# A change to a kernel

A Trainium2 kernel in raw Bass. Each change is traced through the code before it is run; then its result is given, and at the end why.

## The inputs

From the reference program:

~~~python
kernel_name = 'mk_sandwich_d2_jaxref_r8_917bb6'
~~~

The reference program's inputs, by name, type and shape:

~~~text
L0_attn_x: float32 [2, 1024, 256]
L0_attn_wq_codes: float32 [256, 2048]
L0_attn_wq_scales: float32 [8, 2048]
L0_attn_bq: float32 [2048]
L0_attn_wk_codes: float32 [256, 2048]
L0_attn_wk_scales: float32 [8, 2048]
L0_attn_bk: float32 [2048]
L0_attn_wv_codes: float32 [256, 2048]
L0_attn_wv_scales: float32 [8, 2048]
L0_attn_bv: float32 [2048]
L0_attn_wo_codes: float32 [2048, 256]
L0_attn_wo_scales: float32 [64, 256]
L0_attn_bo: float32 [256]
L0_ffn_gate_w: float32 [704, 256]
L0_ffn_up_w: float32 [704, 256]
L0_ffn_down_w: float32 [256, 704]
L0_ffn_gate_s: float32 [704]
L0_ffn_up_s: float32 [704]
L0_ffn_down_s: float32 [256]
L1_attn_w_attn: float32 [256, 768]
L1_attn_b_attn: float32 [768]
L1_attn_w_proj: float32 [256, 256]
L1_attn_b_proj: float32 [256]
L1_ffn_gate_w: float32 [16, 256]
L1_ffn_Wg: float32 [16, 256, 128]
L1_ffn_Wu: float32 [16, 256, 128]
L1_ffn_Wd: float32 [16, 128, 256]
L1_ffn_sWg: float32 [256, 256]
L1_ffn_sWu: float32 [256, 256]
L1_ffn_sWd: float32 [256, 256]
~~~

## The kernel

This version passes the check below. Parts that the changes do not touch are left out, as marked.

~~~python
import itertools
from contextlib import ExitStack
import concourse.bass as bass
from concourse import mybir
F32 = mybir.dt.float32
F32R = mybir.dt.float32r
F16 = mybir.dt.float16
BF16 = mybir.dt.bfloat16
ALU = mybir.AluOpType
ACT = mybir.ActivationFunctionType
AX = mybir.AxisListType
P = 128
BATCH, SEQ, C = 2, 1024, 256
TOK = BATCH * SEQ
TT = TOK // P
KC = C // P
NB = 512
GT = NB // P
# ... lines 19 to 30 left out
    def __init__(self, sem, base=0):
        self.sem, self.base, self.n = sem, base, 0
# ... lines 33 to 42 left out
class Stage:
# ... lines 44 to 47 left out
    def halves(self, n, shape):
        return [self.sb(f"{n}_{h}", shape, F32R) for h in ("hi", "lo")]
    def sem(self, n):
        return self.ctx.enter_context(self.nc.semaphore(f"{self.name}_{n}"))
# ... lines 52 to 57 left out
    for kt in range(KC):
# ... lines 59 to 87 left out
class Norm:
    groups = TT // GT
    EARLIER, LATER = slice(0, GT // 2), slice(GT // 2, GT)
    sizes = dict(stats=TT * 6, mean_var=TT * 2, power=GT, veps=TT, neg_mean=TT, rstd=TT, offset=TT)
    def __init__(self, nc, ctx, k, name, *, x=None, load=False, out=None, bank=0, room, ahead=0):
        self.nc, self.k, self.x, self.load, self.out, self.bank = nc, k, x, load or x is None, out, bank
        self.ahead, self.meanwhile = ahead, nothing
        self.done = dict(gpsimd=ahead, scalar=ahead, vector=ahead)
        self.scalings = 0
        self.lag = 0 if x is None else 2
        st = Stage(nc, ctx, name)
        small, at = {}, 0
        for n, size in self.sizes.items():
            small[n] = room[:, at:at + size]
            at += size
        self.stats = small["stats"].rearrange("p (t n) -> p t n", t=TT)
        self.mean_var = small["mean_var"].rearrange("p (t n) -> p t n", t=TT)
# ... lines 105 to 110 stand in the diff
        if out is None:
            self.x_stats, self.x_ready, self.x_normed = (st.sem(n) for n in ("x_stats", "x_ready", "x_normed"))
            self.turned, self.hi_done, self.lo_done = (st.sem(n) for n in ("turned", "hi_done", "lo_done"))
        else:
            self.stored = st.sem("stored")
        if x is not None:
            self.x_final = st.sem("x_final")
        self.link = Count(self.own)
    def tiles(self, g):
        return range(g * GT, (g + 1) * GT)
    def part(self, a, g):
        return a[:, g * GT:(g + 1) * GT, :]
# ... lines 123 to 128 stand in the diff
                self.load_x(sp, g)
        if self.out is not None:
            rows = self.out.rearrange("(g t p) c -> g p t c", t=GT, p=P)
            for g in range(self.groups - 1):
                sp.wait_ge(self.x_final, g + 1)
                sp.dma_start(rows[g], self.part(self.x, g)).then_inc(self.stored, 16)
            for n, tiles in enumerate((self.LATER, self.EARLIER)):
                sp.wait_ge(self.x_final, self.groups + n)
                sp.dma_start(rows[self.groups - 1][:, tiles, :], self.part(self.x, self.groups - 1)[:, tiles, :]).then_inc(self.stored, 16)
# ... lines 138 to 140 left out
    def scale_and_offset(self, pool, g, stats, ready):
        n = self.scalings
        self.scalings += 1
        cols = slice(g * GT, (g + 1) * GT)
        pool.wait_ge(stats, g + 1)
        mean, var = (self.mean_var[:, cols, which] for which in range(2))
# ... lines 147 to 152 left out
    def early_gpsimd(self, pool, g):
        if self.x is not None:
# ... lines 155 to 157 left out
    def scale_x(self, pool, g):
        if self.out is None:
            self.scale_and_offset(pool, g, self.x_stats, self.x_ready)
# ... lines 161 to 163 left out
    def gpsimd(self, pool):
        if not self.done["gpsimd"]:
            self.prepare(pool)
        for g in range(self.done["gpsimd"], self.groups):
# ... lines 168 to 170 left out
    def statistics(self, dve, src, g, ready, parts=range(3)):
        nc, link = self.nc, self.link
        tiles = list(self.tiles(g))
        for part in parts:
            if part < 2:
                for t in tiles[part * GT // 2:(part + 1) * GT // 2]:
                    link.inc(nc.vector.bn_stats(self.stats[:, t, :], src[:, t, :]))
            else:
                link.wait(dve)
                for t in tiles:
                    ins = nc.vector.bn_aggr(self.mean_var[:, t, :], self.stats[:, t, :])
                ins.then_inc(ready, 1)
    def normalise(self, src, g, done, of=slice(0, GT)):
        for t in self.tiles(g)[of]:
            ins = self.nc.scalar.activation(self.k.acc[:, t, :], src[:, t, :], ACT.Identity, bias=self.offset[:, t:t + 1],
                                            scale=self.rstd[:, t:t + 1])
        ins.then_inc(done, 1)
    def add(self, dve, g):
        if self.x is None:
            dve.wait_ge(self.loaded[g], 16)
        elif self.load and g == self.groups - 1:
            dve.wait_ge(self.loaded[1], 16)
        elif self.load:
            dve.wait_ge(self.loaded[0], 16 * max(self.ahead, g + 1))
        if self.x is not None:
            dve.wait_ge(self.acc_normed, g + 1)
            x = self.part(self.x, g)
            self.nc.vector.tensor_tensor(x, x, self.part(self.k.acc, g), ALU.add).then_inc(self.x_final, 1)
    def piece(self, dve, what, g, part):
        if what == "acc":
            self.statistics(dve, self.k.acc, g, self.acc_stats, (part,))
        elif what == "x":
            dve.wait_ge(self.x_final, g + 1)
            self.statistics(dve, self.x, g, self.x_stats, (part,))
        else:
            dve.wait_ge(self.acc_normed, g + 1)
            tiles = slice(part * GT // 2, (part + 1) * GT // 2)
            x = self.part(self.x, g)[:, tiles, :]
            ins = self.nc.vector.tensor_tensor(x, x, self.part(self.k.acc, g)[:, tiles, :], ALU.add)
            if part:
                ins.then_inc(self.x_final, 1)
    def stats_x(self, dve, g):
        if self.out is None:
            if self.x is not None:
                dve.wait_ge(self.x_final, g + 1)
            self.statistics(dve, self.k.acc if self.x is None else self.x, g, self.x_stats)
    def add_up(self, dve, g):
        self.add(dve, g)
        self.stats_x(dve, g)
    def stats_acc(self, dve, g):
        self.statistics(dve, self.k.acc, g, self.acc_stats)
    def scale_acc(self, pool, g):
        self.scale_and_offset(pool, g, self.acc_stats, self.acc_ready)
    def normalise_acc(self, act, g):
        act.wait_ge(self.acc_ready, g + 1)
        self.normalise(self.k.acc, g, self.acc_normed)
    def early_vector(self, dve, g):
        if self.x is not None:
            self.stats_acc(dve, g)
        if g >= self.ahead + self.lag:
            self.add_up(dve, g - self.lag)
    def early_scalar(self, act, g):
        if self.x is not None:
# ... lines 234 to 236 left out
    def add_gpsimd(self, pool, g):
        pool.wait_ge(self.acc_normed, g + 1)
        x = self.part(self.x, g)
        self.nc.gpsimd.tensor_tensor(x, x, self.part(self.k.acc, g), ALU.add).then_inc(self.x_final, 1)
# ... lines 241 to 244 left out
    def finish_vector(self, dve):
# ... lines 246 to 257 left out
        nc.vector.tensor_tensor(x, x, self.part(self.k.acc, g)[:, self.EARLIER, :], ALU.add).then_inc(self.x_final, 1)
# ... lines 259 to 270 left out
    def banks(self, g):
        return self.k.psum[:, self.bank + g % 2 * KC:self.bank + (g % 2 + 1) * KC, :]
    def columns(self, half, g, kts):
        return self.k.xT[half][:, kts, g * NB:(g + 1) * NB]
    def turn(self, pe, g, banks, kts=range(KC)):
        pe.wait_ge(self.x_normed, g + 1)
        for n, kt in enumerate(kts):
            for j, t in enumerate(self.tiles(g)):
                ins = self.nc.tensor.transpose(banks[:, n, j * P:(j + 1) * P],
                                               self.k.acc[:, t, kt * P:(kt + 1) * P], self.k.ident[:])
        return ins
    def take_hi(self, act, g, banks, kts=range(KC)):
        self.nc.scalar.activation(self.columns(0, g, slice(kts[0], kts[-1] + 1)), banks, ACT.Copy).then_inc(self.hi_done, len(kts))
    def take_turned(self, act, g):
        act.wait_ge(self.turned, g + 1)
        self.take_hi(act, g, self.banks(g))
    def take_lo(self, dve, g, banks, kts=range(KC)):
        dve.wait_ge(self.hi_done, g * KC + kts[-1] + 1)
        cols = slice(kts[0], kts[-1] + 1)
        self.nc.vector.tensor_tensor(self.columns(1, g, cols), banks, self.columns(0, g, cols).bitcast(F32),
                                     ALU.subtract).then_inc(self.lo_done, len(kts))
    def tensor(self, pe):
        if self.out is None:
            for g in range(self.groups):
# ... lines 295 to 298 left out
                self.turn(pe, g, self.banks(g)).then_inc(self.turned, 1)
# ... lines 300 to 327 left out
HP = 2
WO = HP * C
ST = SEQ // P
QG = ST // GT
BATCH_GROUPS = TT // GT // BATCH
def attention0_stage(nc, k, name, ins, after, mlp):
    scale = float(D0) ** -0.5
    passes = H0 // HP
    nq = KC * HP * D0
# ... lines 337 to 348 left out
    SCALE_Q, MULTIPLY = 10, {12: 0, 13: 1, 18: 2, 28: 3}
# ... lines 350 to 389 left out
        for part in range(2):
# ... lines 391 to 393 left out
    def uses_of(m, slot):
        found = []
        for kind, unit, per_pass in (("qk", qk_unit(slot), QK), ("out", out_unit(m, slot), OUTS), ("v", v_unit(m, slot), V)):
            if unit is not None and there(m, unit, per_pass):
# ... lines 398 to 416 left out
        at = ring_place(m, kind, unit) - 2
# ... lines 418 to 421 left out
    with ExitStack() as ctx:
        st = Stage(nc, ctx, name)
        staged = k.x[:].rearrange("p t c -> p (t c)")
        qk_codes_in, qk_scales_in, v_in, wo_in = (staged[:, n * 2 * nq:(n + 1) * 2 * nq] for n in range(4))
        codes = [qk_codes_in[:, 0:nq], qk_codes_in[:, nq:], v_in[:, 0:nq], wo_in[:, 0:nq]]
        scales = [qk_scales_in[:, 0:nq], qk_scales_in[:, nq:], v_in[:, nq:], wo_in[:, nq:]]
# ... lines 428 to 440 left out
        norm = Norm(nc, ctx, k, "norm0", room=v_whole[:, ST - 2:, :].rearrange("p t d -> p (t d)"))
# ... lines 442 to 449 left out
        def sem(n):
            own_sems.append(nc.alloc_semaphore(f"{name}_{n}"))
            return own_sems[-1]
# ... lines 453 to 457 left out
            sem(n) for n in ("multiplied", "w_hi_done", "wo_hi_done", "scale_set", "split"))
        qk_full, qk_hi_done, qk_done = (sem(n) for n in ("qk_full", "qk_hi_done", "qk_done"))
        v_full, v_taken, v_hi_done, v_done = (sem(n) for n in ("v_full", "v_taken", "v_hi_done", "v_done"))
        score_full, max_ready, exp_done, turned = (sem(n) for n in ("score_full", "max_ready", "exp_done", "turned"))
        stored = [sem(f"stored{n}") for n in range(STORES)]
        fetched = [sem(f"fetched{n}") for n in range(2)]
# ... lines 464 to 469 stand in the diff
        flipped, flip_taken, flip_lo_done = sem("flipped"), sem("flip_taken"), sem("flip_lo_done")
        block = ctx.enter_context(nc.Block())
        scores = lambda tile: k.psum[:, tile % 2 * 2:tile % 2 * 2 + 2, :]
        o_bank = lambda group: k.psum[:, 4 + group % 2, :]
        by_query = lambda a: a.rearrange("p (a t n) -> p t a n", a=NSQ, n=SQ)
        in_runs = lambda a: a.rearrange("p (t a n) -> p t a n", a=NSQ, n=SQ)
# ... lines 476 to 482 left out
        def probT_part(part, kt):
            group, j = part // GT, part % GT
            hi, lo = probT_hi[:, j, kt % 2, :, :, :], probT_lo[:, group % 2, :, :, kt, :]
            return [hi.rearrange("p a t n -> p (a t n)"), lo.rearrange("p a t n -> p (a t) n")]
        def part_pair(part):
            group, j = part // GT, part % GT
            lo = probT_lo[:, group % 2, :, :, 2 * j:2 * j + 2, :].rearrange("p a t k n -> p (a t) k n")
            return probT_hi[:, j, :, :, :, :].rearrange("p k a t n -> p (a t) k n"), lo
        in_tiles = lambda a: a.rearrange("p (at n) -> p at n", n=SQ)
        flip_home = v_whole[:].rearrange("p t d -> p (t d)").rearrange("p (k a t n) -> p k a t n", k=ST, a=NSQ, t=len(FLIPPED))
        def tile_of_pair(part, t):
            group, j = part // GT, part % GT
            lo = probT_lo[:, group % 2, :, t, 2 * j:2 * j + 2, :]
            return probT_hi[:, j, :, :, t, :].rearrange("p k a n -> p a k n"), lo
        def split_lo(engine, part, done):
            hi, lo = part_pair(part)
            engine.tensor_tensor(lo, f32(lo), f32(hi), ALU.subtract).then_inc(done, 1)
# ... lines 500 to 516 left out
        def v_piece(piece):
            head, p = piece // 2 % 2, piece % 2
            return slice(p * GT, (p + 1) * GT), head_cols(head)
        @block.sync
        def _(sp):
            def weights_of(m, cols):
                return ins["w_qkvo"][bass.ds(m, 1)].squeeze(0)[:, cols]
            def load_weights(m, first_col, some, done):
                cols = slice(first_col, first_col + some)
                sp.dma_start(staged[:, cols], weights_of(m, cols)).then_inc(done, 16)
            def load_bias(m, done):
                sp.dma_start(bias_all[:], ins["b_qkv"][bass.ds(m, 1)].squeeze(0)).then_inc(done, 16)
            def set_acc(t):
                sp.dma_start(k.acc[:, t, :], ins["bo"].partition_broadcast(P)).then_inc(acc_set, 16)
            def next_weights(m, what):
                if what == "qk codes":
# ... lines 533 to 536 left out
                    load_weights(m + 1, 0, 2 * nq, landed_qk)
                elif what == "qk scales":
                    load_weights(m + 1, 2 * nq, 2 * nq, landed_qk)
# ... lines 540 to 542 left out
                elif what == "v":
                    load_weights(m + 1, 4 * nq, 2 * nq, landed_v)
                else:
                    wait(sp, wo_ready, m, 2, 2)
                    load_weights(m + 1, 6 * nq, 2 * nq, landed_o)
            def next_stage(what):
                if what == "x 0":
                    sp.wait_ge(wqk_ready, 2 * (passes - 1))
                    after.load_x(sp, 0)
                elif what == "x 1":
                    after.load_x(sp, 1)
# ... lines 554 to 556 left out
                else:
                    sp.wait_ge(wo_ready, 2 * passes)
                    mlp.load_first(sp)
            def store(m, tile):
# ... lines 561 to 563 left out
                sp.wait_ge(turned, group * GT + (tile % GT + 1))
# ... lines 565 to 572 left out
            def between(m, tile):
                if first(m) and tile in SET_ACC:
                    sp.wait_ge(norm.turned, norm.groups)
# ... lines 576 to 581 left out
            def exchange(m):
                for group in range(GROUPS):
                    tiles = range(group * GT, (group + 1) * GT)
                    for t in tiles[:3]:
# ... lines 586 to 588 left out
                    for t in tiles[:2]:
                        fetch(m, t)
                    if not flips(m, tiles[3]):
                        store(m, tiles[3])
                    between(m, tiles[3])
                    for t in tiles[2:]:
                        if not flips(m, t):
                            fetch(m, t)
            def load_rest():
# ... lines 598 to 605 stand in the diff
            load_weights(0, nq, nq, landed_first)
            load_weights(0, 3 * nq, nq, landed_first)
            load_bias(0, landed_first)
            for g in range(QG, norm.groups):
                norm.load_x(sp, g)
            load_weights(0, 4 * nq, 2 * nq, landed)
            load_weights(0, 6 * nq, 2 * nq, landed)
            sp.wait_ge(norm.turned, QG)
# ... lines 614 to 621 left out
        flat = lambda t: t[:].rearrange("p a b c -> p (a b c)")
        qk_codes = qk_codes_in.rearrange("p (x k n) -> p x k n", x=2, k=KC)
        head_cols = lambda head: slice(head * D0, (head + 1) * D0)
# ... lines 625 to 627 left out
        def _(pool):
# ... lines 629 to 632 left out
            def first_weights():
# ... lines 634 to 638 left out
                norm.scale_x(pool, QG)
                pool.wait_ge(landed, 2 * 16)
                values = slice(2 * nq, 3 * nq)
                nc.gpsimd.tensor_tensor(codes[2], codes[2], scales[2], ALU.mult).then_inc(split, 1)
                pool.wait_ge(split, 1)
                nc.gpsimd.tensor_tensor(flat(w[0])[:, values], codes[2], one[:].broadcast_to([P, nq]), ALU.mult).then_inc(split, 1)
                pool.wait_ge(split, 2)
                nc.gpsimd.tensor_tensor(flat(w[1])[:, values], codes[2], f32(flat(w[0])[:, values]), ALU.subtract).then_inc(wv_ready, 1)
                for g in range(QG + 1, norm.groups):
# ... lines 648 to 656 left out
            def weights(m, at):
                if not last(m):
                    if at == SCALE_Q:
                        wait(pool, landed_qk, m, 3 * 16, 3 * 16)
                        nc.gpsimd.tensor_tensor(scales[0], scales[0], scale_row[:].broadcast_to([P, nq]),
                                                ALU.mult).then_inc(split, 1)
                    if at in MULTIPLY:
                        which = MULTIPLY[at]
                        if which == 0:
                            wait(pool, split, m, 1, 5)
                        elif which > 1:
                            wait(pool, (landed_v, landed_o)[which - 2], m, 16, 16)
                        nc.gpsimd.tensor_tensor(codes[which], codes[which], scales[which], ALU.mult).then_inc(multiplied, 1)
                    if at in QK_LO:
# ... lines 671 to 673 left out
                        hi, lo = (by_row(h[:, 0:2, :, head_cols(head)]) for h in w)
                        nc.gpsimd.tensor_tensor(lo, by_row(qk_codes[:, :, :, head_cols(head)]), f32(hi), ALU.subtract)
# ... lines 676 to 678 left out
                    if at == V_LO:
                        wait(pool, w_hi_done, m, 3, 2)
                        wait(pool, v_taken, m, V, V)
                        values = slice(2 * nq, 3 * nq)
                        nc.gpsimd.tensor_tensor(flat(w[1])[:, values], codes[2], f32(flat(w[0])[:, values]), ALU.subtract)
# ... lines 684 to 694 left out
            def slot(m, at):
                part = at + 1 - WEIGH_AT
                if first(m) and part == 0:
                    pool.wait_ge(early_hi, 1)
                    hi, lo = probT_part(part, 0)
                    nc.gpsimd.tensor_tensor(lo, f32(lo), f32(in_tiles(hi)), ALU.subtract).then_inc(early_lo, 1)
                    pool.wait_ge(hi_done, 1)
                    hi, lo = probT_part(part, 1)
                    nc.gpsimd.tensor_tensor(lo, f32(lo), f32(in_tiles(hi)), ALU.subtract).then_inc(lo_done, 1)
                elif there(m, part, PARTS):
                    wait(pool, hi_done, m, PARTS, part + 1)
                    if with_flips(m, part):
                        for t in range(GT - len(FLIPPED)):
                            hi, lo = tile_of_pair(part, t)
                            ins = nc.gpsimd.tensor_tensor(lo, f32(lo), f32(hi), ALU.subtract)
# ... lines 710 to 713 left out
                if piece is not None and there(m, piece, V_PIECES):
# ... lines 715 to 731 left out
        def _(pe):
# ... lines 733 to 740 left out
            def project_qk(m, unit):
                b, head, which, c = qk_part(m, unit)
                cols = head_cols(head)
                tokens = slice(b * SEQ + c * NB, b * SEQ + (c + 1) * NB)
# ... lines 745 to 749 left out
                project(nc, ring_bank(m, "qk", unit), lambda kt: [h[:, which, kt, cols] for h in w],
# ... lines 751 to 815 left out
            def slot(m, at):
                if there(m, at + 1, TILES):
                    score(m, at + 1)
                if first(m) and at in TURN_AT:
                    g = TURN_AT[at]
                    if g > QG:
                        pe.wait_ge(norm.lo_done, g * KC)
                    norm.turn(pe, g, turn_banks(g)).then_inc(norm.turned, 1)
# ... lines 824 to 828 left out
                    flip(tile)
                if last(m) and at in TURN_X:
                    g = TURN_X[at]
                    pe.wait_ge(flip_lo_done, GT)
                    after.turn(pe, g, last_turn_banks(g)).then_inc(after.turned, 1)
                if last(m) and at in FIRST_PRODUCTS:
                    mlp.first_product(pe, FIRST_PRODUCTS[at], after.lo_done, first_lo_done)
# ... lines 836 to 847 stand in the diff
            project_qk(0, 2)
            project_qk(0, 3)
            each_slot(pe, slot)
        @block.scalar
        def _(act):
            def take_qk(m, unit):
                b, head, which, c = qk_part(m, unit)
                wait(act, qk_full, m, QK, unit + 1)
                to = (q, key)[which][0][:, head, c * NB:(c + 1) * NB]
                nc.scalar.activation(to, ring_bank(m, "qk", unit), ACT.Identity,
                                     bias=bias_qk[:, which * HP + head:which * HP + head + 1]).then_inc(qk_hi_done, 1)
            def exp(m, tile):
                wait(act, max_ready, m, TILES, tile + 1)
                wait(act, turned, m, TILES, tile - 1)
# ... lines 862 to 869 left out
            def probT_take(m, part):
# ... lines 871 to 875 left out
                if with_flips(m, part):
                    for t in range(GT - len(FLIPPED)):
                        hi, lo = tile_of_pair(part, t)
                        nc.scalar.activation(hi, f32(lo), ACT.Copy)
# ... lines 880 to 884 left out
                if first(m) and part == 0:
                    hi, lo = probT_part(part, 0)
                    nc.scalar.activation(in_tiles(hi), f32(lo), ACT.Copy).then_inc(early_hi, 1)
                    hi, lo = probT_part(part, 1)
                    nc.scalar.activation(in_tiles(hi), f32(lo), ACT.Copy).then_inc(hi_done, 1)
                    return
                hi, lo = part_pair(part)
                nc.scalar.activation(hi, f32(lo), ACT.Copy).then_inc(hi_done, 1)
# ... lines 893 to 902 left out
            def weights(m, at):
                if not last(m):
# ... lines 905 to 910 left out
                    if at == V_HI:
                        wait(act, multiplied, m, 4, 3)
                        wait(act, v_full, m, V, V)
                        nc.scalar.activation(flat(w[0])[:, 2 * nq:3 * nq], codes[2], ACT.Copy).then_inc(w_hi_done, 1)
# ... lines 915 to 919 left out
            def slot(m, at):
# ... lines 921 to 925 left out
                if first(m) and at in TAKE_AT:
                    g = TAKE_AT[at]
                    act.wait_ge(norm.turned, g + 1)
                    norm.take_hi(act, g, turn_banks(g))
                unit = qk_unit(at)
                if unit is not None and there(m, unit, QK):
# ... lines 932 to 934 left out
                if first(m) and at == 0:
                    norm.normalise_x(act, QG + 1)
                piece = v_split_at(m, at)
                if piece is not None and there(m, piece, V_PIECES):
# ... lines 939 to 941 left out
                if last(m):
# ... lines 943 to 945 left out
                        after.normalise_x(act, NORM_X[at])
                    if at == min(FIRST_HI):
                        nc.scalar.activation(neg_max[:, 0:1], neg_max[:, 0:1], ACT.Silu)
                    if at in FIRST_HI:
                        mlp.first_hi(act, FIRST_HI[at], first_scaled, first_hi)
                    if at in TAKE_X:
                        g = TAKE_X[at]
# ... lines 953 to 963 stand in the diff
            each_slot(act, slot)
        @block.vector
        def _(dve):
            steps = norm.link
            def first_weights(which):
                at = slice(which * nq, (which + 1) * nq)
                hi, lo = (flat(h)[:, at] for h in w)
                dve.wait_ge(landed_first if which else consts, 3 * 16)
# ... lines 972 to 977 stand in the diff
                wait(dve, qk_hi_done, m, QK, unit + 1)
                hi, lo = (h[:, head, c * NB:(c + 1) * NB] for h in (q, key)[which])
                nc.vector.scalar_tensor_tensor(
                    out=lo, in0=ring_bank(m, "qk", unit),
                    scalar=bias_qk[:, which * HP + head:which * HP + head + 1],
                    in1=f32(hi), op0=ALU.add, op1=ALU.subtract).then_inc(qk_done, 1)
# ... lines 984 to 995 left out
            def turn_prob(m, tile):
                wait(dve, exp_done, m, TILES, tile + 1)
                wait(dve, stored[(tile - 2) % STORES], m, 16 * TILES // STORES, 16 * ((tile - 2) // STORES + 1))
                nc.vector.transpose(turned_prob[:, tile % 2, :], prob[:, tile % 2, :]).then_inc(turned, 1)
# ... lines 1000 to 1006 left out
            def flip_lo(part):
                dve.wait_ge(hi_done, (passes - 1) * PARTS + part + 1)
                j = part % GT
                for tile in FLIPPED:
                    hi, lo = tile_of_pair(part, tile % GT)
                    whole = scores(tile)[:, j // 2, j % 2 * 2 * P:(j % 2 + 1) * 2 * P].rearrange("p (k a n) -> p a k n", k=2, a=NSQ)
                    ins = nc.vector.tensor_tensor(lo, whole, f32(hi), ALU.subtract)
# ... lines 1014 to 1017 left out
            def invert(m, group):
                cols = slice(group % GT * GT, (group % GT + 1) * GT)
                nc.vector.reciprocal(over_total[:, cols], total[:, cols]).then_inc(inverted, 1)
            def add_up(m, unit):
                group, part = unit // 2, unit % 2
                b, c = group // GT % BATCH, group % QG
                if part == 0:
                    wait(dve, inverted, m, GROUPS, group + 1)
                wait(dve, out_full, m, OUTS, unit + 1)
                bank = ring_bank(m, "out", unit)
                for j in range(2):
                    t = part * 2 + j
                    to, at = k.acc[:, b * ST + c * GT + t, :], group % GT * GT + t
                    so_far = k.acc[:, (b + 1) * ST - 1, :] if first(m) and group in (0, 1, GT) else to
                    add = nc.vector.scalar_tensor_tensor(out=to, in0=bank[:, j * C:(j + 1) * C], scalar=over_total[:, at:at + 1],
                                                         in1=so_far, op0=ALU.mult, op1=ALU.add)
                add.then_inc(added, 1)
            def slot(m, at):
# ... lines 1036 to 1045 left out
                if first(m) and at in TAKE_AT:
                    norm.take_lo(dve, TAKE_AT[at], turn_banks(TAKE_AT[at]))
# ... lines 1048 to 1051 left out
                for kind, unit in uses_of(m, at):
                    (take_qk_lo if kind == "qk" else take_v if kind == "v" else add_up)(m, unit)
                for tile in TAKE_FLIP.get(at, ()) if last(m) else ():
                    take_flip(tile)
                if last(m):
                    if at in STATS_ACC:
                        g = STATS_ACC[at]
                        dve.wait_ge(added, (passes - 1) * OUTS + (6 if g == 0 else 8))
                        after.stats_acc(dve, g)
                    if at in ADD_X:
                        after.add(dve, ADD_X[at])
                    if at in STATS_X:
                        after.stats_x(dve, STATS_X[at])
                    if at == SCALE_MLP:
# ... lines 1066 to 1079 stand in the diff
            each_slot(dve, slot)
            mlp.scale_third(dve)
    nc.clear_and_free_semaphores(own_sems)
    nc.all_engine_barrier()
def f32(ap):
    return ap.bitcast(F32)
class Mlp0:
    def __init__(self, nc, ctx, k, w_dram, scales_dram, out_scale):
        st = Stage(nc, ctx, "mlp0_in")
# ... lines 1089 to 1096 left out
        self.w_first = [self.lending.enter_context(nc.sbuf_tensor(f"mlp0_w_first_{h}", [P, 3, KC, HP * D0], F32R, side="right"))
                        for h in ("hi", "lo")]
# ... lines 1099 to 1101 left out
    def load_first(self, sp):
        sp.dma_start(self.first_part, self.w_dram[0]).then_inc(self.landed[0], 16)
        sp.dma_start(self.first_row, self.out_scale.partition_broadcast(P)).then_inc(self.landed[0], 16)
        sp.dma_start(self.scales[:], self.scales_dram.rearrange("s p n -> p s n")).then_inc(self.landed[0], 16)
# ... lines 1106 to 1116 left out
    def scale_first(self, dve, done):
        dve.wait_ge(self.landed[0], 48)
        dve.wait_ge(self.landed[1], 16)
        for part in (self.first_part, self.second_part):
            self.scale_down(part, self.first_row).then_inc(done, 1)
    def first_hi(self, act, e, scaled, done):
        act.wait_ge(scaled, e + 1)
        self.nc.scalar.activation(self.first_halves[0][:, e, :], (self.first_part, self.second_part)[e], ACT.Copy).then_inc(done, 1)
    def first_lo(self, pool, hi_done, done):
        for e, part in enumerate((self.first_part, self.second_part)):
            pool.wait_ge(hi_done, e + 1)
            self.nc.gpsimd.tensor_tensor(self.first_halves[1][:, e, :], part, f32(self.first_halves[0][:, e, :]),
                                         ALU.subtract).then_inc(done, 1)
    def first_product(self, pe, which, x_done, w_done):
        if which == 0:
            pe.wait_ge(x_done, KC)
            pe.wait_ge(w_done, 1)
        first_col = which * self.cols_up
        project(self.nc, self.k.psum[:, which, :],
# ... lines 1136 to 1140 left out
    def block(self, before, after, early):
# ... lines 1142 to 1149 left out
        sides = (slice(0, P // 2), slice(P // 2, P))
# ... lines 1151 to 1166 left out
        with self.lending, ExitStack() as ctx:
# ... lines 1168 to 1183 left out
            last_sums = lambda bank: k.acc[:, TT - GT + bank * GT // 2:TT - GT + (bank + 1) * GT // 2, :].rearrange("p t n -> p (t n)")
# ... lines 1185 to 1201 left out
            def _(pe):
                def turn(norm, kind, g):
                    wait_slot(pe, (kind, g))
                    norm.turn(pe, g, slot((kind, g))).then_inc(norm.turned, 1)
                def gate_up(s):
# ... lines 1207 to 1214 left out
                    banks = slot(("step", s))
                    gates = lambda kt: weights(slice(kt * IM, (kt + 1) * IM))
                    ups = lambda kt: weights(slice(cols_up + kt * IM, cols_up + (kt + 1) * IM))
                    if narrow(s):
                        for half, (cols_of, full) in enumerate(((gates, gate_full), (ups, up_full))):
                            at = slice(c * NB + half * HALF_NB, c * NB + (half + 1) * HALF_NB)
                            project(nc, banks[:, half, 0:HALF_NB], cols_of, lambda kt: [h[:, kt, at] for h in k.xT]).then_inc(full, 1)
                        return
                    project(nc, banks[:, 0, :], gates, x).then_inc(gate_full, 1)
                    project(nc, banks[:, 1, :], ups, x).then_inc(up_full, 1)
# ... lines 1225 to 1272 left out
            def _(act):
# ... lines 1274 to 1302 left out
                def take_hi(norm, kind, g):
                    act.wait_ge(norm.turned, g + 1)
                    norm.take_hi(act, g, slot((kind, g)))
# ... lines 1306 to 1414 left out
class Moe:
# ... lines 1416 to 1418 left out
        st = Stage(nc, ctx, "moe")
        self.nc, self.k, self.w_dram, self.router_dram, self.norm, self.final = nc, k, w_dram, router_dram, norm, final
# ... lines 1421 to 1487 left out
        waits = {at.start // P: count for count, at in self.parts_of(p)}
# ... lines 1489 to 1516 left out
    def turn(self, pe, g):
        self.norm.turn(pe, g, self.k.psum[:, self.aux[0]:self.aux[1] + 1, :]).then_inc(self.norm.turned, 1)
# ... lines 1519 to 1550 left out
        for count, at in self.parts_of(p):
# ... lines 1552 to 1559 left out
    def logits_of(self, b, bank):
        tiles = self.tiles(b)
        return self.k.psum[:, bank, tiles.start * N_EXPERT:tiles.stop * N_EXPERT]
    def sigmoid_of(self, dve, b, bank):
# ... lines 1564 to 1566 left out
        self.nc.vector.reciprocal(self.score[:, self.tiles(b), :].rearrange("p t e -> p (t e)"), scores).then_inc(self.score_ready, 1)
    def sigmoid(self, act, b, bank):
        tiles = slice(b * TT // BATCH, (b + 1) * TT // BATCH)
# ... lines 1570 to 1573 left out
    def scalar(self, act, p):
# ... lines 1575 to 1583 left out
        if p in self.TAKE_HI:
            act.wait_ge(self.norm.turned, self.TAKE_HI[p] - BATCH_GROUPS + 1)
# ... lines 1586 to 1592 left out
    def split_lo(self, pool, v, part):
        cols = self.part_cols[part]
        pool.wait_ge(self.w_hi_done[part], v + 1)
        hi, lo = (self.half_of(half, v, cols) for half in range(2))
        self.nc.gpsimd.tensor_tensor(lo, self.staged[v % self.STAGED][:, cols], f32(hi), ALU.subtract).then_inc(self.w_ready[part], 1)
# ... lines 1598 to 1600 left out
        for count, at in self.parts_of(p):
# ... lines 1602 to 1625 left out
        for count, at in self.parts_of(p):
            self.nc.vector.tensor_tensor(self.hidden[p % 2][:, at], self.k.psum[:, self.slots[p % 2][1], at], self.gate_act[p % 2][:, at],
                                         ALU.mult).then_inc(self.prod_done, 1)
    def add_up(self, dve, p):
        e, c, v = self.steps[p]
        for j in range(GT):
            if j % 2 == 0:
                dve.wait_ge(self.down_full, 2 * p + j // 2 + 1)
            t = c * GT + j
            by, acc = self.weigh[:, e * TT + t:e * TT + t + 1], self.k.acc[:, t, :]
            if e == 0:
                ins = self.nc.vector.tensor_scalar(acc, self.down_tile(j), by, None, ALU.mult)
            else:
                ins = self.nc.vector.scalar_tensor_tensor(out=acc, in0=self.down_tile(j), scalar=by, in1=acc,
                                                          op0=ALU.mult, op1=ALU.add)
            if j % 2:
                ins.then_inc(self.acc_done, 1)
    def tiles(self, b):
        return slice(b * TT // BATCH, (b + 1) * TT // BATCH)
    def find_best(self, dve, b):
        dve.wait_ge(self.score_ready, b + 1)
        tiles = self.tiles(b)
        for t in range(tiles.start, tiles.stop):
            self.link.inc(self.nc.vector.max(self.best[:, t, :], self.score[:, t, :]))
    def take_best(self, dve, b):
        self.link.wait(dve)
        tiles = self.tiles(b)
        for t in range(tiles.start, tiles.stop):
            self.link.inc(self.nc.vector.match_replace(self.rest[:, t, :], self.best[:, t, :], self.score[:, t, :], -1.0))
    def weigh_best(self, dve, b):
        nc, link, tiles = self.nc, self.link, self.tiles(b)
# ... lines 1657 to 1695 left out
ROWS = 64
# ... lines 1697 to 1699 left out
def attention1_stage(nc, k, name, ins, mlp, previous, before, after, moe):
# ... lines 1701 to 1765 left out
    SECOND_BANKS_FROM = 18
# ... lines 1767 to 1770 left out
    for step, job in in_order:
        base = 4 if step >= SECOND_BANKS_FROM else 6
        if job[0] == "max":
            banks = (base, base + 1)
        else:
            banks = (base + sum(j[0] != "max" and (t >= SECOND_BANKS_FROM) == (step >= SECOND_BANKS_FROM)
# ... lines 1777 to 1820 left out
    with ExitStack() as ctx:
        st = Stage(nc, ctx, name)
# ... lines 1823 to 1844 left out
        rows = lambda h: slice(h % 2 * ROWS, (h % 2 + 1) * ROWS)
        chunk = lambda c: slice(c * NB, (c + 1) * NB)
        batch_of = lambda half: half // passes
        flat = lambda a: a.rearrange("p a b -> p (a b)")
# ... lines 1849 to 1906 left out
        def take_stack(act, of, c, part, misc):
            pair, which = divmod(part, 2)
# ... lines 1909 to 1928 left out
        def take_shift(dve, half, c, fills):
# ... lines 1930 to 1932 left out
            hi, lo = (places.rearrange("p t i (pair part) -> p t pair i part", part=2)[:, :, :, :, n] for n in range(2))
# ... lines 1934 to 1944 left out
            nc.vector.tensor_copy(hi, by_pair(of_tile)).then_inc(peak_done, 1)
            dve.wait_ge(peak_done, 3 * half + (1 if c == 0 else 3))
            nc.vector.tensor_tensor(lo, by_pair(of_tile), f32(hi), ALU.subtract).then_inc(shift_ready, 1)
# ... lines 1948 to 1951 left out
        class Early:
# ... lines 1953 to 1964 left out
            def gpsimd(self, pool, step):
                if step == 6:
                    split_weights(pool, 0)
                if step == 9:
                    pool.wait_ge(wv_landed, 32)
                    nc.gpsimd.tensor_tensor(flat(wv[0][:]), wv_in[:], one[:].broadcast_to([P, KC * C]), ALU.mult).then_inc(split, 1)
                if step == 11:
                    pool.wait_ge(split, 2)
                    nc.gpsimd.tensor_tensor(flat(wv[1][:]), wv_in[:], f32(flat(wv[0][:])), ALU.subtract).then_inc(wv_ready, 1)
                if step == 12:
                    nc.gpsimd.tensor_tensor(flat(wp[0][:]), wp_in[:], one[:].broadcast_to([P, passes // 2 * C]), ALU.mult).then_inc(split, 1)
                if step == 14:
                    pool.wait_ge(split, 3)
                    nc.gpsimd.tensor_tensor(flat(wp[1][:]), wp_in[:], f32(flat(wp[0][:])), ALU.subtract).then_inc(wp_ready, 1)
# ... lines 1979 to 1992 left out
            def tensor(self, pe, step, when):
                for job in early_jobs.get(step, ((), ()))[when]:
                    kind, n, part = job
                    self.wait_banks(pe, had_before[job])
                    banks = [k.psum[:, bank, :] for bank in early_bank[job]]
# ... lines 1998 to 2000 left out
                    elif kind == "project":
                        project_qk(pe, 0, n, banks[0]).then_inc(misc_full, 1)
# ... lines 2003 to 2008 left out
                    else:
                        place_shift(pe, 0, n, banks[0]).then_inc(misc_full, 1)
# ... lines 2011 to 2022 left out
            def vector(self, dve, step, when):
# ... lines 2024 to 2031 left out
                for job in early_jobs.get(step, ((), ()))[when]:
                    kind, n, part = job
                    banks = [k.psum[:, bank, :] for bank in early_bank[job]]
# ... lines 2035 to 2071 left out
        for fill in range(first_fill, HALVES * HALF_FILLS):
            turn = fill - first_fill
# ... lines 2074 to 2114 left out
        def make_y(eng, tensor_tensor, of, c, parts=range(2)):
            done = splits(of, c) - (4 if of % 2 else 1)
# ... lines 2117 to 2121 left out
            if 0 in parts:
                tensor_tensor(factor, o[:, c, :], factor, ALU.mult).then_inc(y_split, 1)
                eng.wait_ge(y_split, done + 1)
# ... lines 2125 to 2130 left out
            eng.wait_ge(y_split, done + 2)
            tensor_tensor(y[0][:], factor, one[:].broadcast_to([P, NB]), ALU.mult).then_inc(y_split, 1)
            eng.wait_ge(y_split, done + 3)
# ... lines 2134 to 2152 left out
        def _(pool):
            def take_v(half):
                m, tiles = half % passes, slice(batch_of(half) * ST, (batch_of(half) + 1) * ST)
# ... lines 2156 to 2494 left out
def build(nc, ins, out):
    with ExitStack() as ctx:
# ... lines 2497 to 2499 left out
        k.x_dram = ins["x"]
        k.acc = sb("acc_sb", [P, TT, C])
        k.xT = [sb(f"xT_{h}", [P, KC, TOK], F32R) for h in ("hi", "lo")]
        k.ident = sb("ident_sb", [P, P])
        k.psum = ctx.enter_context(nc.psum_tensor("psum", [P, 8, NB], F32))
# ... lines 2505 to 2576 left out
    for which, parts in enumerate(((0, 1, 0), (0, 0, 1))):
        for h, (n, part), d in itertools.product(range(HG), enumerate(parts), range(D1)):
# ... lines 2579 to 2591 left out
~~~

## The check

Each version is built for the chip and then run in the instruction-level simulator with its race detector on. The run must end, and the outputs must be finite and agree with the reference within bounds. A version can fail by a data race, a semaphore race, a deadlock, NaN or inf, wrong values, a read of memory that it has not written, or a refusal by the build. The simulator fills memory that was never written with NaN and refuses most reads of bytes that still belong to an earlier tile. The race detector takes semaphore waits and drains, with what follows from them, as order. Queue order serves between TensorE's matmuls and transposes, except in the row-tile case below; on another engine it does not order a compute instruction's write after an earlier compute instruction's read, whatever the distance. It also counts as data races, when nothing orders them, two engines on one PSUM bank and 32-partition quadrant, reads included; two matmuls from different row tiles of one tiling mode into one bank and quadrant; and two Pool instructions in which different Q7 cores both read or both write the same 16 partitions, the cores being counted from each operand's start partition. A wait on an engine's compute instruction covers its earlier compute instructions. Most reads of SBUF or PSUM bytes last written under another tensor's name are refused, padding included.

## Change 1, to the kernel above

~~~diff
--- before.py
+++ after.py
@@ -105,6 +105,8 @@
         self.power, self.veps, self.neg_mean, self.rstd = (small[n] for n in ("power", "veps", "neg_mean", "rstd"))
         self.offset = small["offset"]
         self.loaded = [st.sem(f"loaded{g}") for g in range(self.groups if x is None else 2 * int(load))]
+        if x is None:
+            self.loaded_later = st.sem("loaded_later")
         self.own, self.pool_own = (st.sem(n) for n in ("own", "pool_own"))
         if x is not None:
             self.acc_stats, self.acc_ready, self.acc_normed = (st.sem(n) for n in ("acc_stats", "acc_ready", "acc_normed"))
@@ -123,6 +125,15 @@
     def load_x(self, sp, g):
         rows = self.k.x_dram.rearrange("(g t p) c -> g p t c", t=GT, p=P)
         sp.dma_start(self.part(self.k.acc if self.x is None else self.x, g), rows[g]).then_inc(self.loaded[g if self.x is None else int(g == self.groups - 1)], 16)
+    def load_first(self, sp):
+        rows = self.k.x_dram.rearrange("(g t p) c -> g p t c", t=GT, p=P)
+        for tiles, done in ((self.EARLIER, self.loaded[0]), (self.LATER, self.loaded_later)):
+            sp.dma_start(self.part(self.k.acc, 0)[:, tiles, :], rows[0][:, tiles, :]).then_inc(done, 16)
+    def add_up_first(self, dve):
+        dve.wait_ge(self.loaded[0], 16)
+        self.statistics(dve, self.k.acc, 0, self.x_stats, (0,))
+        dve.wait_ge(self.loaded_later, 16)
+        self.statistics(dve, self.k.acc, 0, self.x_stats, (1, 2))
     def sync(self, sp):
         if self.load:
             for g in range(self.groups):
@@ -464,6 +475,7 @@
         hi_done, lo_done, weighed = (sem(n) for n in ("hi_done", "lo_done", "weighed"))
         o_hi_done, o_done, out_full, added, inverted = (
             sem(n) for n in ("o_hi_done", "o_done", "out_full", "added", "inverted"))
+        half_turned = sem("half_turned")
         first_scaled, first_hi, first_lo_done = (sem(n) for n in ("first_scaled", "first_hi", "first_lo_done"))
         idle_set = sem("idle_set")
         early_hi, early_lo = sem("early_hi"), sem("early_lo")
@@ -598,8 +610,8 @@
                 for tile in range(TILES - len(FLIPPED) - 2, TILES - len(FLIPPED)):
                     sp.wait_ge(stored[tile % STORES], passes * GROUPS * 16)
                 mlp.load_home(sp)
-            for g in range(QG):
-                norm.load_x(sp, g)
+            norm.load_first(sp)
+            norm.load_x(sp, 1)
             sp.dma_start(k.ident[:], ins["ident"]).then_inc(consts, 16)
             load_weights(0, 0, nq, consts)
             load_weights(0, 2 * nq, nq, consts)
@@ -836,12 +848,14 @@
             pe.wait_ge(idle_set, 1)
             idle_products(IDLE_AT_FIRST)
             pe.wait_ge(consts, 3 * 16)
-            norm.turn(pe, 0, norm.banks(0)).then_inc(norm.turned, 1)
+            norm.turn(pe, 0, norm.banks(0)[:, 0:1, :], (0,)).then_inc(half_turned, 1)
+            norm.turn(pe, 0, norm.banks(0)[:, 1:2, :], (1,)).then_inc(norm.turned, 1)
             idle_products(IDLE_THEN)
             pe.wait_ge(first_w, 1)
             pe.wait_ge(norm.lo_done, KC)
             project_qk(0, 0)
-            norm.turn(pe, 1, norm.banks(1)).then_inc(norm.turned, 1)
+            norm.turn(pe, 1, norm.banks(1)[:, 0:1, :], (0,)).then_inc(half_turned, 1)
+            norm.turn(pe, 1, norm.banks(1)[:, 1:2, :], (1,)).then_inc(norm.turned, 1)
             pe.wait_ge(first_w, 2)
             project_qk(0, 1)
             pe.wait_ge(norm.lo_done, QG * KC)
@@ -953,11 +967,17 @@
                         act.wait_ge(after.turned, g + 1)
                         after.take_hi(act, g, last_turn_banks(g))
             norm.normalise_x(act, 0)
-            norm.take_turned(act, 0)
+            act.wait_ge(half_turned, 1)
+            norm.take_hi(act, 0, norm.banks(0)[:, 0:1, :], (0,))
+            act.wait_ge(norm.turned, 1)
+            norm.take_hi(act, 0, norm.banks(0)[:, 1:2, :], (1,))
             norm.normalise_x(act, 1)
             act.wait_ge(scale_set, 5)
             take_qk(0, 0)
-            norm.take_turned(act, 1)
+            act.wait_ge(half_turned, 2)
+            norm.take_hi(act, 1, norm.banks(1)[:, 0:1, :], (0,))
+            act.wait_ge(norm.turned, 2)
+            norm.take_hi(act, 1, norm.banks(1)[:, 1:2, :], (1,))
             for unit in range(1, 4):
                 take_qk(0, unit)
             norm.normalise_x(act, QG)
@@ -972,6 +992,9 @@
                 steps.step(dve, nc.vector.scalar_tensor_tensor(out=codes[which], in0=codes[which], scalar=1.0 if which else scale,
                                                                in1=scales[which], op0=ALU.mult, op1=ALU.mult))
                 steps.step(dve, nc.vector.tensor_copy(hi, codes[which]))
+            def first_weights_lo(which):
+                at = slice(which * nq, (which + 1) * nq)
+                hi, lo = (flat(h)[:, at] for h in w)
                 nc.vector.tensor_tensor(lo, codes[which], f32(hi), ALU.subtract).then_inc(first_w, 1)
             def take_qk_lo(m, unit):
                 b, head, which, c = qk_part(m, unit)
@@ -1066,14 +1089,18 @@
                         mlp.scale_first(dve, first_scaled)
                     if at in TAKE_X:
                         after.take_lo(dve, TAKE_X[at], last_turn_banks(TAKE_X[at]))
-            for g in range(QG):
-                norm.add_up(dve, g)
+            norm.add_up_first(dve)
+            norm.add_up(dve, 1)
             first_weights(0)
+            first_weights_lo(0)
             first_weights(1)
-            norm.take_lo(dve, 0, norm.banks(0))
+            for kt in range(KC):
+                norm.take_lo(dve, 0, norm.banks(0)[:, kt:kt + 1, :], (kt,))
+            first_weights_lo(1)
             norm.add_up(dve, QG)
             take_qk_lo(0, 0)
-            norm.take_lo(dve, 1, norm.banks(1))
+            for kt in range(KC):
+                norm.take_lo(dve, 1, norm.banks(1)[:, kt:kt + 1, :], (kt,))
             for unit in range(1, 4):
                 take_qk_lo(0, unit)
             norm.add_up(dve, QG + 1)
~~~

### Trace

1. Hunks in order.
- `Norm.__init__`: new semaphore `loaded_later` when `x is None`.
- New `Norm.load_first`: two DMAs into `k.acc` tiles 0-1 and 2-3. New `add_up_first`: statistics of group 0 in parts.
- `half_turned` is allocated with `sem(...)` into `own_sems`.
- Sync queue: `load_first` then `load_x(sp, 1)` replace the loop.
- PE: each of turns 0 and 1 becomes two turns of one `kt`, on slices of `norm.banks(g)`.
- ACT: `take_turned` becomes two waits and two `take_hi` calls per group.
- DVE: the low half of the first weights moves into `first_weights_lo`, and `take_lo` runs once per `kt`.

2. Sizes. P=128, TOK=2048, TT=16, KC=2, NB=512, GT=4, ST=8, so QG=2 and there are 4 groups. The old `range(QG)` is 0 and 1, so `load_first` plus `load_x(sp, 1)` covers the same bytes. `EARLIER` is slice(0,2) and `LATER` is slice(2,4), which together are tiles 0 to 3. Source and destination are both [128, 2, 256].

3. Can the two loads be confused on one semaphore? The loop pairs `EARLIER` with `loaded[0]` and `LATER` with `loaded_later`, 16 each. The Trainium skill warns that two in-flight DMAs sharing a semaphore can fill each other's count; here each has its own. `dve.wait_ge(self.loaded[0], 16)` precedes part 0 and `dve.wait_ge(self.loaded_later, 16)` precedes parts 1 and 2.

4. Tiles read per part. Part 0 takes `tiles[0:2]` and part 1 takes `tiles[2:4]`. Four `bn_stats` go through `link.inc`; part 2 runs `link.wait(dve)`, then four `bn_aggr`, the last raising `x_stats` to 1. The pool's `wait_ge(stats, 1)` therefore follows both loads. `normalise_x(act, 0)` overwrites `acc` only after `x_ready`, which descends from that aggregate, so neither the later DMA nor the `bn_stats` reads race with it. The body of `normalise_x` is left out, but its place in the chain is untouched. Group 1 still uses `loaded[1]` through `add_up(dve, 1)`.

5. PE banks. `banks(0)` is psum banks `bank` and `bank+1`, each 512 fp32, exactly one 2 KiB bank. `norm.banks(0)[:, 0:1, :]` with kts `(0,)` gives n=0, kt=0: four transposes at columns 0, 128, 256, 384 of the first bank, reading `acc[:, t, 0:128]`. The second call has n=0 on the slice `1:2` and kt=1, so it writes the second bank from `acc[:, t, 128:256]`. The source column uses `kt` and the bank index uses `n`, so the slices line up. Group 1 uses `bank+2` and `bank+3`. Each call returns its last transpose for the increment.

6. Is there a bank conflict when ACT starts early? ACT waits `half_turned >= 1`, raised by the fourth transpose; the Trainium skill says matmuls complete in program order, so bank 0 of the pair is complete. ACT then reads it while PE writes the next bank, and collisions are counted per bank and quadrant. ACT reads the second bank only after `norm.turned >= 1`. For group 1 the counts are 2 and 2. All four waits match.

7. DVE against ACT in these banks. `take_lo` with `(0,)`, g=0 waits `hi_done >= 0*2+0+1 = 1`; with `(1,)` it waits 2. `take_hi` adds `len(kts) = 1` each time, so 1 then 2. For g=1 the waits are 3 and 4, against increments to 3 and 4. DVE reads bank kt only after ACT has finished it; meanwhile ACT is on the other bank. The shapes are [128, 1, 512] on both sides: `columns(0, g, slice(kt, kt+1))` for `xT` and the one-bank slice for PSUM. DVE has one PSUM input, `banks`, and the other is SBUF, so the operands are legal.

8. Does PE reuse a bank or read `xT` too soon? `pe.wait_ge(norm.lo_done, KC)` needs 2; the two `take_lo` calls add 1 each, so 2 arrives only after kt=1. `QG*KC = 4` is met after group 1's second call. That implies both `hi` writes through `hi_done`. `idle_products` and `project_qk` keep their places relative to these waits; their bank choices are partly left out and unaltered.

9. Removed and moved instructions in the weights. `first_weights(which)` ends in `steps.step(dve, nc.vector.tensor_copy(hi, codes[which]))`. The body of `step` is left out, but the instruction is built before the call, and the old code read `hi` right after it. `first_weights_lo` recomputes the same `at`, `hi` and `lo`, so it reads names already written. For which=1, only `take_lo` of group 0, in `xT[1]`, comes between. `first_w` goes to 1 after `first_weights_lo(0)` and 2 after `first_weights_lo(1)`, in the order PE waits: 1 before `project_qk(0, 0)`, 2 before `project_qk(0, 1)`.

10. Could the later `first_w` of 2 close a cycle? DVE at `take_lo` needs ACT's `hi_done`, which needs `half_turned` and `turned` from turn 0, which need `x_normed >= 1` and `consts`. PE issues turn 0 before any `first_w` wait. PE then waits `first_w >= 1`, already given, and `lo_done >= 2`, given before DVE issues `first_weights_lo(1)`. PE's turn 1 comes before its wait for `first_w >= 2`. ACT's `take_qk(0, 0)` needs `project_qk(0, 0)`, which needs only those. No cycle appears. Pool lines 634-638 are left out; no printed line there waits on `first_w`.

11. Other users of `norm.turned`. `sp.wait_ge(norm.turned, QG)` and `between` expect one increment per group. The first half goes to `half_turned`, so `turned` still reaches 1 and 2, on the last transpose of each group. A bias DMA over `acc` cannot pass unread columns.

12. Semaphore housekeeping. `half_turned` is cleared with `own_sems`; `loaded_later` lives in `st`'s context like `loaded`. Two more names out of the 256 on the core, of which some are reserved; the total in use cannot be formed from what is printed.

13. Weighing. No fault was met. The riskiest new access is ACT's read of the first bank of the pair while PE still writes the next, closed by `act.wait_ge(half_turned, 1)` together with the one-bank slice. What remains uncertain is the semaphore total and the left-out pool lines. The forecast is that the version passes.

Verdict before the run: it passes the check (chance of passing: 92 in 100).

### Result

The version passed the check.

## Why change 1 passed

A near version failed with a semaphore race:

~~~text
SemaphoreRace: DVE (I-4920) waits for semaphore $150 norm0_loaded0 >= 16, which can be met by SP (I-52) (incremented it to 16) and also by SP (I-53) (incremented it to 32): on hardware the wait may pass after either.
~~~

From that version to this one:

~~~diff
--- before.py
+++ after.py
@@ -106,4 +106,6 @@
         self.offset = small["offset"]
         self.loaded = [st.sem(f"loaded{g}") for g in range(self.groups if x is None else 2 * int(load))]
+        if x is None:
+            self.loaded_later = st.sem("loaded_later")
         self.own, self.pool_own = (st.sem(n) for n in ("own", "pool_own"))
         if x is not None:
@@ -126,10 +128,10 @@
     def load_first(self, sp):
         rows = self.k.x_dram.rearrange("(g t p) c -> g p t c", t=GT, p=P)
-        for tiles in (self.EARLIER, self.LATER):
-            sp.dma_start(self.part(self.k.acc, 0)[:, tiles, :], rows[0][:, tiles, :]).then_inc(self.loaded[0], 16)
+        for tiles, done in ((self.EARLIER, self.loaded[0]), (self.LATER, self.loaded_later)):
+            sp.dma_start(self.part(self.k.acc, 0)[:, tiles, :], rows[0][:, tiles, :]).then_inc(done, 16)
     def add_up_first(self, dve):
         dve.wait_ge(self.loaded[0], 16)
         self.statistics(dve, self.k.acc, 0, self.x_stats, (0,))
-        dve.wait_ge(self.loaded[0], 2 * 16)
+        dve.wait_ge(self.loaded_later, 16)
         self.statistics(dve, self.k.acc, 0, self.x_stats, (1, 2))
     def sync(self, sp):
~~~

The place most easily broken is the load of group 0, now split into two DMAs. `load_first` sends `EARLIER` (tiles 0-1) and `LATER` (tiles 2-3) from the sync queue, and `add_up_first` starts `bn_stats` on tiles 0-1 before the second has landed.

The near version put both on `self.loaded[0]`, 16 each. Its message says that the DVE wait for `norm0_loaded0 >= 16` can be met by I-52 (to 16) and also by I-53 (to 32); likely these are the two halves. The deciding rule comes from the message, and the Trainium skill's page on DMA gives the mechanism: each transfer's increments come from engines finishing independently, so increments of the second can fill the count of the first, and two in-flight DMAs need a semaphore each where a wait counts only the first and nothing orders the second's increments after that wait or after the first's.

The passing version pairs `(self.LATER, self.loaded_later)` and waits `dve.wait_ge(self.loaded_later, 16)` before parts 1 and 2. Each wait then has a single source of 16.

The split turns are kept right by `half_turned`: ACT waits 1 and 2 there and 1 and 2 on `norm.turned`, always for the bank that PE has left, and `take_lo` waits `hi_done` 1 to 4.

On a chip. No chip run of this version is shown, and a pass in the simulator leaves that open.

The trace in hindsight. The forecast was right. Step 3 decided it: it asked whether the two loads could be confused on one semaphore and closed it with `loaded_later`, which is what the near version lacked. Step 13, however, named the ACT read of the first bank as the riskiest access, while the near version's fault lay in the loads. The counts hold: `hi_done` 1, 2, 3, 4; `lo_done` 2 and 4; `half_turned` and `turned` 1 and 2.

Steps 4, 8, 9 and 10 leaned on left-out lines (`normalise_x`, `idle_products`, `step`, the pool's first weights). The pass settles these for the simulator, and the semaphore total left open in step 12 for the build.

To carry over. When one DMA is split in two so that a reader can start on the first half, check that each half increments its own semaphore, unless the second half's increments are ordered after the wait for the first or after the first half's increments; without that order a threshold of 16 on a shared one can be met by the other half.
